# A change to a kernel

A Trainium2 kernel in raw Bass. Each change is traced through the code before it is run; then its result is given, and at the end why.

## The inputs

From the reference program:

~~~python
kernel_name = 'mk_early_fusion_d1_tok_img256_r4_ac461f'
~~~

The reference program's inputs, by name, type and shape:

~~~text
x: float32 [4, 64, 128, 64]
txt: float32 [4, 512, 64]
L0_tok_W: float32 [64, 1152]
L0_attn_ln_gamma: float32 [64]
L0_attn_ln_beta: float32 [64]
L0_attn_Wq: float32 [64, 64]
L0_attn_bq: float32 [64]
L0_attn_Wk: float32 [64, 64]
L0_attn_bk: float32 [64]
L0_attn_Wv: float32 [64, 64]
L0_attn_bv: float32 [64]
L0_attn_Wpos: float32 [64, 64]
L0_attn_u_bias: float32 [4, 16]
L0_attn_v_bias: float32 [4, 16]
L0_attn_Wout: float32 [64, 64]
L0_attn_bout: float32 [64]
L0_ffn_Wq_pk: float32 [64, 512]
L0_ffn_pk_keys: float32 [2, 64, 8, 32]
L0_ffn_Wq: float32 [64, 512]
L0_ffn_keys_table: float32 [32768, 64]
L0_ffn_values_table: float32 [32768, 64]
L0_ffn_Wo: float32 [512, 64]
~~~

## The kernel

This version passes the check below. Parts that the changes do not touch are left out, as marked.

~~~python
from contextlib import ExitStack
import numpy as np
import concourse.bass as bass
from concourse import mybir
F32 = mybir.dt.float32
U32 = mybir.dt.uint32
I32 = mybir.dt.int32
ALU = mybir.AluOpType
ACT = mybir.ActivationFunctionType
AX = mybir.AxisListType
P = 128
B, C, T, V = 4, 64, 128, 64
PATCH, STRIDE = 16, 8
NPATCH = (T + STRIDE - PATCH) // STRIDE + 1
FREQ = PATCH // 2 + 1
D = 64
TXT = 512
S = V * NPATCH + TXT
NT = S // P
NTOK = V * NPATCH // P
H1, DH1 = 4, 16
H2, DH2 = 8, 64
NKEY, TOPK, DKEY = 64, 16, 32
NKV = NKEY * NKEY
EPS = 1e-5
LOWEST = -3.0e38
# ... lines 27 to 35 stand in the diff
    ang = div[:, None] * pos[None, :]
    pe = np.concatenate([np.sin(ang), np.cos(ang)], 0).astype(np.float32)
# ... lines 38 to 40 left out
    rot = np.stack([np.concatenate([f, g], 0) / root for a in (lo, up)
                    for f, g in ((np.cos(a), np.cos(a)), (-np.sin(a), np.sin(a)))], 1).astype(np.float32)
    rot = np.ascontiguousarray(rot.reshape(D, 4, NT, P).transpose(2, 0, 1, 3))
    i, j = np.arange(P)[:, None], np.arange(P + 1)[None, :]
    upper = (j[:, :P] >= i + 2).astype(np.int32)
    seam = (j == i + 1).astype(np.int32)
    future = np.where(j[:, :P] > i, np.float32(LOWEST), np.float32(0)).astype(np.float32)
# ... lines 48 to 62 stand in the diff
    own = t // 4
    if unit[0] == "pk":
# ... lines 65 to 67 left out
def columns_of(unit, g):
    n = S if unit[0] == "rel" else (unit[1] % NT + 1) * P
    return min(n, (g + 1) * BANK) - g * BANK
# ... lines 71 to 88 stand in the diff
            for (before, between), u in zip(slots, units)]
def pipelined(slots):
# ... lines 91 to 93 left out
    for n, (before, u, between) in enumerate(slots):
# ... lines 95 to 110 left out
def steps(after=True):
    order = pipelined([s for r in range(1, NT + 1) for s in row(r, 0, NT + 4 if after else NT)])
    return order + [("wo", NT - 1), ("store", NT - 1)] + ([("carry", NT)] if after else [])
class Plan:
    def __init__(self, order):
        self.order = order
        self.s, self.t, self.exp, self.unit = {}, {}, {}, {}
        self.total = dict.fromkeys(("s", "t", "act", "dve", "unit"), 0)
        s_last, t_last, at = [None] * 4, [None] * 3, 0
        def scores(key, banks):
            self.s[key] = [(self.total["s"] + n, bank, s_last[bank]) for n, bank in enumerate(banks)]
            self.total["s"] += len(banks)
        def turned(key):
# ... lines 124 to 127 left out
        for step in order:
            kind = step[0]
            if kind == "fill":
# ... lines 131 to 133 left out
                if u[0] == "rel":
                    scores(u, [3] + blocks_of(u))
                    at = 0
                else:
                    n = len(blocks_of(u))
                    scores(u, [(at + i) % 4 for i in range(n)])
                    at = (at + n) % 4
            elif kind == "exp":
                u = step[1]
                banks = [use[1] for use in self.s[u]]
# ... lines 144 to 155 left out
            elif kind == "rot":
                scores(step, [0, 1, 2, 3])
                self.total["dve"] += 1
# ... lines 159 to 176 stand in the diff
    def walk_batches(eng, walk):
        walk(OPENING, 0, lambda what, n: n)
# ... lines 179 to 181 left out
    with ExitStack() as ctx:
        def sb(name, shape, dt=F32):
            return ctx.enter_context(nc.sbuf_tensor(name, shape, dt))
        def sem(name):
            return ctx.enter_context(nc.semaphore(name))
        ps = ctx.enter_context(nc.psum_tensor("ps", [P, 8 * BANK], F32))
        S_ps = ps[:, 0:4 * BANK]
        X_ps = ps[:, 3 * BANK:4 * BANK]
        T_ps = [ps[:, (4 + i) * BANK:(5 + i) * BANK] for i in range(3)]
# ... lines 191 to 196 stand in the diff
        v1 = sb("v1", [P, NT, H1, DH1])
        kT = sb("kT", [P, H2 // 2, S + P])
        vT = sb("vT", [P, H2 // 2, P])
        v2 = sb("v2", [P, NT, H2 // 2, 2, DH2])
        union = sb("union", [P, 16384])
# ... lines 202 to 207 stand in the diff
        sim = sb("sim", [P, 2 * H2, NKEY])
        scratch_v = sb("scratch_v", [P, 2048])
# ... lines 210 to 214 left out
        wq2 = sb("wq2", [D, P]); wk2 = sb("wk2", [D, P]); wv = sb("wv", [D, D]); wout = sb("wout", [P, H1, D])
        wpos = sb("wpos", [D, 2, H1, D])
# ... lines 217 to 226 stand in the diff
        wtok_p = v2[0:PATCH].rearrange("p a b e c -> p (a b e c)")[:, 0:C * D]
        h0s = kT[:, 0, 768:1536].rearrange("p (t d) -> p t d", t=NT)
# ... lines 229 to 246 left out
        pkT = union[:, 15872:16384].rearrange("p (a b) -> p a b", a=4)
        best = sb("best", [P, 16, TOPK]); best_i = sb("best_i", [P, 16, TOPK], U32)
        i1s = sb("i1s", [P, H2, TOPK])
        cand = sb("cand", [P, H2, NCAND])
        fin = sb("fin", [P, H2, TOPK]); fin_pos = sb("fin_pos", [P, H2, TOPK], U32)
# ... lines 252 to 259 stand in the diff
        wtok_made = sem("wtok_made"); wtok_out = sem("wtok_out"); wtok_in = sem("wtok_in"); w18_used = sem("w18_used")
        bias_made = sem("bias_made")
        x_in = [sem(f"x_in{i}") for i in range(2)]; emb_made = sem("emb_made"); emb_kept = sem("emb_kept"); tok_made = sem("tok_made"); tok_kept = sem("tok_kept")
        ln_made = sem("ln_made"); xT_made = sem("xT_made"); xT_kept = sem("xT_kept"); xT_stored = sem("xT_stored"); h0_stored = sem("h0_stored"); k_stored = sem("k_stored"); v_stored = sem("v_stored")
        pad_stored = sem("pad_stored"); staged_free = sem("staged_free"); kv_in = sem("kv_in"); h0_used = sem("h0_used"); h0_in = [sem(f"h0_in{i}") for i in range(2)]; k_made = sem("k_made"); k_kept = sem("k_kept"); v_made = sem("v_made"); v_kept = sem("v_kept")
        scores_ready = sem("scores_ready")
        freed = {"act": sem("freed_by_act"), "dve": sem("freed_by_dve")}
        max_ready = sem("max_ready")
        turned = sem("turned")
        turned_kept = sem("turned_kept")
        feat_ready = sem("feat_ready")
        key_half = sem("key_half")
        rot_in = [sem(f"rot_in{i}") for i in range(2)]; xt_in = [sem(f"xt_in{i}") for i in range(2)]
        x2_ready = sem("x2_ready"); band_ready = sem("band_ready")
        exp_asked = sem("exp_asked"); exp_made = sem("exp_made")
# ... lines 275 to 280 stand in the diff
        h0_dram = nc.dram_tensor("h0_scratch", (B * S, D), F32, kind="Internal").ap()
        k_dram = nc.dram_tensor("k_scratch", (D, B * S), F32, kind="Internal").ap()
        v_dram = nc.dram_tensor("v_scratch", (B * S, H1 * DH1), F32, kind="Internal").ap()
# ... lines 284 to 290 stand in the diff
        passed = sem("passed")
        def stand(eng):
            eng.sem_inc(passed, 1)
        block = ctx.enter_context(nc.Block())
        @block.sync
        def _(sp):
            for s in out_done:
                sp.sem_inc(s, 16)
            sp.dma_start(w18, a["w18"]).then_inc(weights_in, 16)
            for dst, name in small:
                sp.dma_start(dst[:], a[name]).then_inc(weights_in, 16)
            for dst, name in rowwise:
                sp.dma_start(dst[:], a[name].partition_broadcast(P)).then_inc(weights_in, 16)
            sp.dma_start(kfeat[0:D, :], a["c_pe"]).then_inc(weights_in, 16)
            for b in range(B):
# ... lines 306 to 312 stand in the diff
            sp.wait_ge(wtok_out, 16)
            for half in range(2):
                sp.dma_start(wtok[half * C:(half + 1) * C, :, :],
                             scratch[half * 8:(half + 1) * 8].rearrange("p c d -> c p d")).then_inc(wtok_in, 16)
            with sp.Fori(0, B // 2) as i:
                for par in range(2):
                    sp.wait_ge(tok_made, i * 2 + par + 1)
# ... lines 320 to 328 left out
            def load_tile(b, t):
                i = t % 2
                if not (isinstance(b, int) and t < 2 and b == 0):
                    sp.wait_ge(feat_ready, b * NT + t + 1)
                    sp.wait_ge(h0_used, b * NT + t - 1)
                sp.dma_start(rot[i][:], a["c_rot"][t % NT]).then_inc(rot_in[i], 16)
                sp.dma_start(xt[i][:], xT_dram[:, bass.ds(b * S + t * P, P + 1)]).then_inc(xt_in[i], 16)
                sp.dma_start(h0[i][:], h0_dram[bass.ds(b * S + t * P, P), :]).then_inc(h0_in[i], 16)
            def load_batch(b):
                sp.dma_start(kfeat[D:P, :], k_dram[:, bass.ds(b * S, S)]).then_inc(kv_in, 16)
                sp.dma_start(v1[:], v_dram[bass.ds(b * S, S), :].rearrange("(t p) (h d) -> p t h d", p=P, h=H1)).then_inc(kv_in, 16)
            def store_tile(b, t):
# ... lines 341 to 360 stand in the diff
                sp.wait_ge(out_done[i], 16 * (B * NT // 2) + 16)
# ... lines 362 to 368 stand in the diff
                pool.wait_ge(xT_kept, b + 1)
                pool.dma_start(xT_dram[:, bass.ds(b * S, S)], xTs).then_inc(xT_stored, 16)
                pool.wait_ge(k_kept, b + 2)
                pool.dma_start(k_dram[:, bass.ds(b * S, S)], kst).then_inc(k_stored, 16)
                pool.wait_ge(v_kept, b + 2)
                pool.dma_start(v_dram[bass.ds(b * S, S), :].rearrange("(t p) (h d) -> p t h d", p=P, h=H1), vst).then_inc(v_stored, 16)
# ... lines 375 to 378 left out
            with pool.Fori(0, B) as b:
                for t in range(NT):
                    pool.wait_ge(index_ready, b * NT + t + 1)
                    stand(pool)
                    for g in range(GROUPS):
                        n = t * GROUPS + g
# ... lines 385 to 394 stand in the diff
            pe.wait_ge(weights_in, 16 * N_LOADS)
            for c in range(C * D // BANK):
# ... lines 397 to 437 left out
            def walk_pe(plan, b, at):
                def score_bank(use):
                    _, _, last = use
                    if last:
                        pe.wait_ge(freed[last[0]], at(last[0], last[1]))
                    elif plan is not OPENING:
                        pe.wait_ge(freed["act"], at("act", 0))
                        pe.wait_ge(freed["dve"], at("dve", 0))
                        stand(pe)
                def turned_bank(key):
                    _, bank, last = plan.t[key]
                    if last is not None:
                        pe.wait_ge(turned_kept, at("t", last + 1))
                    elif plan is not OPENING:
                        pe.wait_ge(turned_kept, at("t", 0))
                    return T_ps[bank]
                def copied(key):
                    pe.wait_ge(turned_kept, at("t", plan.t[key][0] + 1 if key in plan.t else 0))
                def fill_rel(u):
                    _, t, h = u
# ... lines 458 to 464 left out
                    uses = plan.s[u]
# ... lines 466 to 481 left out
                def fill_pk(u):
                    _, t, h = u
# ... lines 484 to 500 left out
                def weigh(u):
# ... lines 502 to 537 left out
                def turn_x(t):
# ... lines 539 to 542 left out
                def both_queries(t):
                    copied(("xT", t))
                    for use, w in ((("qT", t), wqf), (("pkT", t), wpk)):
                        bank = turned_bank(use)
                        for q in range(4):
                            last = pe.matmul(bank[:, q * P:(q + 1) * P], w[:, q * P:(q + 1) * P], x2T[:],
                                             start=True, stop=True)
# ... lines 550 to 568 stand in the diff
                    pe.wait_ge(band_ready, b * (NT * GROUPS) + n + 1)
                    pe.wait_ge(gathered[n % RING], b * (NT * GROUPS // RING * GROUP * 16) + (n // RING + 1) * GROUP * 16)
# ... lines 571 to 584 left out
                def turn_values(t):
# ... lines 586 to 589 left out
                    last.then_inc(turned, 1)
                def output(t):
                    copied(("out", ("pk", t, H2 - 1)))
                    bank = turned_bank(("wo", t))
                    n = DH2 if t % NT == 0 else P
                    for h in range(H2):
# ... lines 596 to 602 stand in the diff
                        (fill_rel if step[1][0] == "rel" else fill_pk)(step[1])
                    elif step[0] in steps_of:
# ... lines 605 to 607 left out
        def _(act):
# ... lines 609 to 630 left out
            def walk_act(plan, b, at):
                def bank_of(key):
                    n, bank, _ = plan.t[key]
                    act.wait_ge(turned, at("t", n + 1))
                    return T_ps[bank]
                def exps(u):
                    i = plan.unit[u] % 2
                    act.wait_ge(max_ready, at("unit", plan.unit[u] + 1))
                    banks = [use[1] for use in plan.s[u]][-len(blocks_of(u)):]
# ... lines 640 to 656 left out
                def half_keys(t):
                    act.wait_ge(scores_ready, at("s", plan.s[("rot", t)][-1][0] + 1))
                    stand(act)
                    for h in range(H1):
                        ins = act.activation(qfeat[D:P, :].rearrange("p (k h i) -> p k h i", k=3, h=H1)[:, :, h, :],
                                             qq[D:P, 0:P].unsqueeze(1).broadcast_to([D, 3, P]), ACT.Copy,
                                             scale=own[D:P, h:h + 1])
# ... lines 664 to 683 stand in the diff
                                   ACT.Copy).then_inc(turned_kept, 1)
                for step in plan.order:
# ... lines 686 to 699 left out
                        copy_bank(step, x2T[:], rows=D, n=P)
                    elif kind == "qT":
# ... lines 702 to 712 stand in the diff
                    elif kind == "index":
                        keep_index(t)
                    elif kind == "mix":
                        keep_mix(*step[1:])
                    elif kind == "mixT":
                        keep_turned_mix(*step[1:])
# ... lines 719 to 725 stand in the diff
        @block.vector
        def _(dve):
            stat_bits = stat[:].bitcast(I32)
            def layer_norm(src, dst, sq, n):
                mean, ssum, var, inv, tmp = (stat[:, k, 0:n] for k in (0, 1, 2, 4, 5))
                half = stat_bits[:, 3, 0:n]
# ... lines 732 to 754 left out
                    dve.tensor_tensor(inv, inv, tmp, ALU.mult)
                    dve.drain()
# ... lines 757 to 769 stand in the diff
                dve.wait_ge(tok_kept, b + 2)
                dve.wait_ge(xT_made, b + 1)
# ... lines 772 to 775 left out
                dve.tensor_tensor(ln_n, ln_n, beta[:].unsqueeze(1).broadcast_to([P, NT, D]), ALU.add).then_inc(ln_made, 1)
                dve.wait_ge(v_made, b + 2)
                dve.tensor_tensor(vst[:, :, :, 0:DH1],
                                  ps[:, 2 * BANK:2 * BANK + NT * D].rearrange("p (t h d) -> p t h d", t=NT, h=H1),
                                  bv[:].rearrange("p (h d) -> p h d", h=H1).unsqueeze(1).broadcast_to([P, NT, H1, DH1]),
# ... lines 781 to 787 stand in the diff
                def copied(key):
                    dve.wait_ge(turned_kept, at("t", plan.t[key][0] + 1))
                def features(t):
                    dve.wait_ge(scores_ready, at("s", plan.s[("rot", t)][-1][0] + 1))
# ... lines 792 to 803 left out
                def greatest(u):
                    kind, t, h = u
                    i = plan.unit[u] % 2
                    uses, blocks = plan.s[u], blocks_of(u)
                    t = t % NT
                    if kind == "rel":
# ... lines 810 to 817 left out
                        uses = uses[1:]
# ... lines 819 to 842 left out
                def after_attention(t):
# ... lines 844 to 848 left out
                    dve.tensor_tensor(h1[t % 4][:], tl_q[:, 0, :], h0[t % 2][:], ALU.add).then_inc(h0_used, 1)
                    dve.drain()
                    layer_norm(h1[t % 4][:].unsqueeze(1), tl_n[:], tl_q[:], 1)
# ... lines 852 to 863 stand in the diff
                        key = ("sim", t)
                        dve.wait_ge(freed["act"], at("act", plan.exp[key] if key in plan.exp else 0))
# ... lines 866 to 900 left out
                def second_top(t, part):
# ... lines 902 to 914 left out
                def soften(t):
# ... lines 916 to 920 left out
                def pick(t, q):
# ... lines 922 to 932 left out
                def weights(t):
                    dve.wait_ge(exp_made, b * NT + t + 1)
                    dve.tensor_reduce(fsum[:], fin[:], AX.X, ALU.add)
# ... lines 936 to 950 stand in the diff
                        greatest(t)
# ... lines 952 to 954 left out
def kernel(**inputs):
# ... lines 956 to 959 left out
    turned = wpos.T.reshape(H1, DH1, D)
# ... lines 961 to 971 left out
    kt, vt = i["L0_ffn_keys_table"], i["L0_ffn_values_table"]
    arrays = {
# ... lines 974 to 980 left out
        "wqf": i["L0_ffn_Wq"], "wpk": i["L0_ffn_Wq_pk"], "wo": stacked(i["L0_ffn_Wo"], H2, 2),
# ... lines 982 to 987 stand in the diff
    nc = bacc.Bacc("TRN2", target_bir_lowering=False, num_devices=1)
# ... lines 989 to 995 left out
~~~

## The check

Each version is built for the chip and then run in the instruction-level simulator with its race detector on. The run must end, and the outputs must be finite and agree with the reference within bounds. A version can fail by a data race, a semaphore race, a deadlock, NaN or inf, wrong values, a read of memory that it has not written, or a refusal by the build. The simulator fills memory that was never written with NaN and refuses most reads of bytes that still belong to an earlier tile. The race detector takes semaphore waits and drains, with what follows from them, as order. Queue order serves between TensorE's matmuls and transposes, except in the row-tile case below; on another engine it does not order a compute instruction's write after an earlier compute instruction's read, whatever the distance. It also counts as data races, when nothing orders them, two engines on one PSUM bank and 32-partition quadrant, reads included; two matmuls from different row tiles of one tiling mode into one bank and quadrant; and two Pool instructions in which different Q7 cores both read or both write the same 16 partitions, the cores being counted from each operand's start partition. A wait on an engine's compute instruction covers its earlier compute instructions. Most reads of SBUF or PSUM bytes last written under another tensor's name are refused, padding included.

## Change 1, to the kernel above

~~~diff
--- before.py
+++ after.py
@@ -27,9 +27,15 @@
 BANK = 512
 SPANS = [(r0, TOPK // (r0 + 1)) for r0 in range(TOPK)]
 NCAND = sum(n for _, n in SPANS)
-RING = 4
+RING = 2
 GROUP = 16
-GROUPS = P // GROUP
+ND = 2
+NG = H2 - ND
+PAIRS = NG // 2
+GROUPS = P * NG * TOPK // P // GROUP
+CHUNKS = NKV // P
+PIECES = 8
+HALF = 8
 def shape_constants():
     div = np.exp(np.arange(0, D, 2, dtype=np.float32) * np.float32(-np.log(10000.0) / D)).astype(np.float64)
     pos = np.arange(S, dtype=np.float64)
@@ -48,15 +54,18 @@
     own = np.zeros((P, 3, H1), np.float32)
     for h in range(H1):
         own[D + h * DH1:D + (h + 1) * DH1, :, h] = 1.0 / root
-    iota = np.tile(np.arange(NCAND, dtype=np.float32), (P, 1))
-    offs = np.tile(np.repeat(np.arange(H2, dtype=np.float32) * NKV, TOPK), (P, 1))
+    offs = np.tile(np.repeat(np.where(np.arange(H2) < NG, np.arange(H2), 0).astype(np.float32) * NKV, TOPK), (P, 1))
+    t = np.arange(P)[:, None]
+    dense = np.concatenate([t // 32 == np.arange(4), t // TOPK == np.arange(8), t % 32 == np.arange(32),
+                            t % TOPK == np.arange(TOPK), t // TOPK % 2 * CHUNKS, np.tile(np.arange(P), (P, 1))],
+                           1).astype(np.float32)
     p, f = np.arange(PATCH)[None, :], np.arange(FREQ)[:, None]
     t = 2 * np.pi * f * p / PATCH
     dft = (np.concatenate([np.cos(t), -np.sin(t)], 0) / np.sqrt(float(PATCH))).astype(np.float32)
     return {"c_pe": pe, "c_rot": rot, "c_upper": upper, "c_seam": seam, "c_future": future,
-            "c_own": own.reshape(P, 3 * H1), "c_iota": iota, "c_offs": offs, "c_dft": dft,
+            "c_own": own.reshape(P, 3 * H1), "c_offs": offs, "c_dft": dft,
             "c_ident": np.eye(P, dtype=np.float32),
-            "c_head": np.repeat(np.eye(H2, dtype=np.float32), TOPK, 0)}
+            "c_head": np.repeat(np.eye(H2, dtype=np.float32), TOPK, 0), "c_dense": dense}
 SELECT_PARTS = 8
 def blocks_of(unit):
     t = unit[1] % NT
@@ -71,18 +80,19 @@
 def row(r, first, limit):
     units = [("rel", r + 2, h) for h in range(H1)] + [("pk", r - 1, h) for h in range(H2)]
     slots = [
-        ([("top", r + 1, 0), ("top", r + 1, 1), ("band", r - 1, 6)], [("mix", r - 1, 6)]),
-        ([("top", r + 1, 2), ("top", r + 1, 3), ("band", r - 1, 7)], [("mixT", r - 1, 6), ("mix", r - 1, 7)]),
-        ([("next", r + 1, 0), ("next", r + 1, 1), ("next", r + 1, 2)], [("mixT", r - 1, 7), ("wo", r - 2)]),
-        ([("next", r + 1, 3), ("cand", r + 1), ("store", r - 2), ("band", r, 0)], [("turnv", r - 1), ("q", r + 3), ("mix", r, 0)]),
-        ([("rot", r + 3), ("second", r + 1, 0), ("band", r, 1)], [("mixT", r, 0), ("mix", r, 1)]),
-        ([("second", r + 1, 1), ("soft", r + 1)], [("mixT", r, 1), ("wout", r + 2)]),
-        ([("ln", r + 2), ("band", r, 2)], [("mix", r, 2)]),
-        ([("pick", r + 1, 0), ("band", r, 3)], [("xT", r + 2), ("mixT", r, 2), ("mix", r, 3)]),
-        ([("pick", r + 1, 1)], [("qT", r + 2), ("mixT", r, 3)]),
-        ([("sim", r + 2), ("pick", r + 1, 2), ("band", r, 4)], [("mix", r, 4)]),
-        ([("pick", r + 1, 3), ("weigh", r + 1), ("band", r, 5)], [("mixT", r, 4), ("mix", r, 5)]),
-        ([], [("mixT", r, 5), ("index", r + 1)]),
+        ([("top", r + 1, 0), ("top", r + 1, 1), ("lows", r, 0), ("hot", r, 0, 0)], [("mixT", r - 1, 4)]),
+        ([("top", r + 1, 2), ("top", r + 1, 3), ("band", r - 1, 5), ("build", r, 0, 0)], [("mix", r - 1, 5)]),
+        ([("next", r + 1, 0), ("next", r + 1, 1), ("next", r + 1, 2), ("hot", r, 0, 1)], [("mixT", r - 1, 5), ("wo", r - 2)]),
+        ([("next", r + 1, 3), ("cand", r + 1), ("store", r - 2), ("band", r, 0), ("build", r, 0, 1)],
+         [("turnv", r - 1), ("q", r + 3), ("mix", r, 0)]),
+        ([("rot", r + 3), ("second", r + 1, 0)], [("apply", r, 0), ("mixT", r, 0)]),
+        ([("second", r + 1, 1), ("soft", r + 1), ("lows", r, 1), ("hot", r, 1, 0), ("band", r, 1)], [("wout", r + 2), ("mix", r, 1)]),
+        ([("ln", r + 2), ("build", r, 1, 0)], [("mixT", r, 1)]),
+        ([("pick", r + 1, 0), ("hot", r, 1, 1), ("band", r, 2)], [("xT", r + 2), ("mix", r, 2)]),
+        ([("pick", r + 1, 1), ("build", r, 1, 1)], [("qT", r + 2), ("mixT", r, 2)]),
+        ([("sim", r + 2), ("pick", r + 1, 2), ("band", r, 3)], [("apply", r, 1), ("mix", r, 3)]),
+        ([("pick", r + 1, 3), ("weigh", r + 1)], [("mixT", r, 3)]),
+        ([("band", r, 4)], [("index", r + 1), ("mix", r, 4)]),
     ]
     ok = lambda s: first <= s[1] < limit
     return [([s for s in before if ok(s)], u if ok(u) else None, [s for s in between if ok(s)])
@@ -159,18 +169,17 @@
                 for bank in range(4):
                     s_last[bank] = ("dve", self.total["dve"])
                 at = 0
-            elif kind == "sim":
-                banks = [at, (at + 1) % 4]
-                at = (at + 2) % 4
-                scores(step, banks)
-                for bank in banks:
+            elif kind in ("sim", "build"):
+                scores(step, [0, 1, 2, 3])
+                for bank in range(4):
                     self.total["act"] += 1
                     s_last[bank] = ("act", self.total["act"])
                 self.exp[step] = self.total["act"]
+                at = 0
             elif kind == "qT":
                 turned(step)
                 turned(("pkT", step[1]))
-            elif kind in ("q", "wo", "wout", "xT", "index", "turnv", "mix", "mixT"):
+            elif kind in ("q", "wo", "wout", "xT", "index", "turnv", "mix", "mixT", "apply"):
                 turned(step)
 def program(nc, a, out):
     OPENING, BATCH, LAST = Plan(opening()), Plan(steps()), Plan(steps(after=False))
@@ -191,6 +200,7 @@
         small_ps = ps[:, 7 * BANK:8 * BANK]
         iota_ps = small_ps[:, 0:NCAND]
         cand_i = small_ps[:, 64:64 + H2 * NCAND].rearrange("p (h c) -> p h c", h=H2)
+        lo_ps, hi_ps, w_ps = (small_ps[:, 464 + i * TOPK:464 + (i + 1) * TOPK] for i in range(3))
         kfeat = sb("kfeat", [P, S])
         xt = [sb(f"xt{i}", [D, P + 1]) for i in range(2)]
         h0 = [sb(f"h0{i}", [P, D]) for i in range(2)]
@@ -202,6 +212,9 @@
         xin = [union[:, i * T * V:(i + 1) * T * V] for i in range(2)]
         rows = [union[:, r * 2048:(r + 1) * 2048].rearrange("p (s d) -> p s d", s=GROUP) for r in range(RING)]
         work = union[:, 8192:8192 + 4 * S]
+        table = union[:, 4096:8192].rearrange("p (c d) -> p c d", d=P)
+        masked = union[:, 13056:14336]
+        low = union[:, 13056:14080].rearrange("p (g l) -> p g l", g=HALF)
         probs = [work[:, i * S:(i + 1) * S] for i in range(2)]
         probsT = work[:, 2 * S:3 * S]
         mixed = [work[:, 3 * S + i * P:3 * S + (i + 1) * P] for i in range(2)]
@@ -217,10 +230,10 @@
         bq2 = sb("bq2", [P, 1]); uv2 = sb("uv2", [P, 1]); bk2 = sb("bk2", [P, 1]); bquv = sb("bquv", [P, 1])
         bv = sb("bv", [P, D]); bout = sb("bout", [P, D]); gamma = sb("gamma", [P, D]); beta = sb("beta", [P, D])
         wqf = sb("wqf", [D, H2 * DH2]); wpk = sb("wpk", [D, 2 * H2 * DKEY]); wo = sb("wo", [P, H2, D])
-        keys = sb("keys", [P, 4, 4 * NKEY])
+        keys = sb("keys", [P, 4, NKEY])
         ident = sb("ident", [P, P]); rot = [sb(f"rot{i}", [D, 4, P]) for i in range(2)]
         upper = sb("upper", [P, P], I32); seam = sb("seam", [P, P + 1], I32); future = sb("future", [P, P])
-        own = sb("own", [P, 3 * H1]); iota = sb("iota", [P, NCAND]); offs = sb("offs", [P, H2 * TOPK])
+        own = sb("own", [P, 3 * H1]); dense = sb("dense", [P, 61 + P]); offs = sb("offs", [P, H2 * TOPK])
         head = sb("head", [P, H2])
         dft = sb("dft", [2 * FREQ, PATCH])
         w18 = kT[0:2 * FREQ].rearrange("p a b -> p (a b)")[:, 0:C * D]
@@ -252,8 +265,14 @@
         picked = sb("picked", [P, H2 * TOPK])
         fsum = sb("fsum", [P, H2])
         weight = sb("weight", [P, H2, TOPK])
-        index = [sb(f"index{i}", [P, P], U32) for i in range(2)]
-        weightT = [sb(f"weightT{i}", [P, P]) for i in range(2)]
+        index = [sb(f"index{i}", [P, NG * TOPK], U32) for i in range(2)]
+        weightT = [sb(f"weightT{i}", [P, NG * TOPK]) for i in range(2)]
+        drawn = sb("drawn", [P, ND * TOPK], U32); drawn_w = sb("drawn_w", [P, ND * TOPK]); chunk = sb("chunk", [P, ND * TOPK], U32)
+        high = union[:, 15872:16384].rearrange("p (g c) -> p g c", g=HALF)
+        spread = sb("spread", [P, CHUNKS, P])
+        own_q, own_a = dense[:, 0:4], dense[:, 4:12]
+        pick_q, pick_a = dense[:, 12:44], dense[:, 44:60]
+        odd, iota = dense[:, 60:61], dense[:, 61:61 + P]
         band = [sb(f"band{i}", [P, GROUP + 1, 4 * H2]) for i in range(2)]
         outt = [sb(f"outt{i}", [P, D]) for i in range(2)]
         weights_in = sem("weights_in"); consts_set = sem("consts_set")
@@ -275,6 +294,9 @@
         weight_ready = sem("weight_ready"); index_ready = sem("index_ready")
         gathered = [sem(f"gathered{i}") for i in range(RING)]
         rows_free = sem("rows_free")
+        hot_ready = sem("hot_ready")
+        table_in = [sem(f"table_in{i}") for i in range(PIECES)]
+        table_free = sem("table_free")
         out_made = sem("out_made")
         out_done = [sem(f"out_done{i}") for i in range(2)]
         xT_dram = nc.dram_tensor("xT_scratch", (D, B * S + 1), F32, kind="Internal").ap()
@@ -284,7 +306,7 @@
         scratch = nc.dram_tensor("wtok_scratch", (PATCH, C, D), F32, kind="Internal").ap()
         small = [(wq2, "wq2"), (wk2, "wk2"), (wv, "wv"), (wout, "wout"), (wo, "wo"), (wpos, "wpos"), (wqf, "wqf"), (wpk, "wpk"),
                  (bq2, "bq2"), (uv2, "uv2"), (bk2, "bk2"), (ident, "c_ident"), (upper, "c_upper"),
-                 (seam, "c_seam"), (future, "c_future"), (own, "c_own"), (iota, "c_iota"), (offs, "c_offs"),
+                 (seam, "c_seam"), (future, "c_future"), (own, "c_own"), (dense, "c_dense"), (offs, "c_offs"),
                  (dft, "c_dft"), (head, "c_head")]
         rowwise = [(bv, "bv"), (bout, "bout"), (gamma, "gamma"), (beta, "beta")]
         N_LOADS = 1 + len(small) + len(rowwise) + 1 + B + 4
@@ -306,7 +328,7 @@
                 sp.dma_start(txts[:, b], a["txt"][b].rearrange("(t p) d -> p t d", p=P)).then_inc(weights_in, 16)
             sp.wait_ge(consts_set, 1)
             for q in range(4):
-                sp.dma_start(keys[q * DKEY:(q + 1) * DKEY, :, q * NKEY:(q + 1) * NKEY],
+                sp.dma_start(keys[q * DKEY:(q + 1) * DKEY],
                              a["keys"][:, q].rearrange("l d k -> d l k")).then_inc(weights_in, 16)
             sp.wait_ge(wtok_made, 1)
             sp.dma_start(scratch.rearrange("p c d -> p (c d)"), wtok_p).then_inc(wtok_out, 16)
@@ -341,20 +363,35 @@
                 sp.wait_ge(out_made, b * NT + t + 1)
                 sp.dma_start(out[bass.ds(b, 1), t * P:(t + 1) * P, :].rearrange("b p d -> (b p) d"),
                              outt[t % 2][:]).then_inc(out_done[t % 2], 16)
+            def load_table(b, t, e):
+                n = ND * t + e
+                for i in range(PIECES):
+                    c = slice(i * CHUNKS // PIECES, (i + 1) * CHUNKS // PIECES)
+                    if not (isinstance(b, int) and b == 0 and n == 0):
+                        sp.wait_ge(table_free, b * (NT * ND * PIECES) + (n - 1) * PIECES + i + 1)
+                    sp.dma_start(table[:, c, :], a["kvd"][e][:, c, :]).then_inc(table_in[i], 16)
             def walk_sp(plan, b, at):
                 if plan is OPENING:
                     load_batch(0)
-                    for t in range(5):
+                    load_table(0, 0, 0)
+                    for t in range(4):
                         load_tile(0, t)
+                    load_table(0, 0, 1)
+                    load_tile(0, 4)
+                    load_table(0, 1, 0)
                     return
                 for r in range(1, NT + 1):
                     if r > 1:
                         store_tile(b, r - 2)
+                    if plan is BATCH or r < NT:
+                        load_table(b, r, 1)
                     if plan is BATCH and r == NT - 3:
                         sp.wait_ge(turned_kept, at("t", plan.t[("out", ("rel", NT - 1, H1 - 1))][0] + 1))
                         load_batch(b + 1)
                     if plan is BATCH or r + 4 < NT:
                         load_tile(b, r + 4)
+                    if plan is BATCH or r + 1 < NT:
+                        load_table(b, r + 1, 0)
                 store_tile(b, NT - 1)
             walk_batches(sp, walk_sp)
             for i in range(2):
@@ -362,7 +399,7 @@
         @block.gpsimd
         def _(pool):
             pool.wait_ge(consts_set, 1)
-            pool.dma_start(xT_dram[:, B * S:B * S + 1], keys[0:D, 0, 200:201], allow_slow_non_contiguous=True).then_inc(pad_stored, 16)
+            pool.dma_start(xT_dram[:, B * S:B * S + 1], band[0][0:D, 0, 0:1], allow_slow_non_contiguous=True).then_inc(pad_stored, 16)
             with pool.Fori(0, B) as b:
                 pool.wait_ge(tok_kept, b + 2)
                 pool.dma_start(h0_dram[bass.ds(b * S, S), :].rearrange("(t p) d -> p t d", p=P), h0s).then_inc(h0_stored, 16)
@@ -385,10 +422,10 @@
                         pool.wait_ge(rows_free, b * (NT * GROUPS) + n + 1)
                         stand(pool)
                         for s in range(GROUP):
-                            token = g * GROUP + s
+                            at = g % PAIRS * 2 * GROUP + g // PAIRS * GROUP + s
                             pool.indirect_dma_start(
                                 rows[n % RING][:, s, :], None, a["kv"],
-                                bass.IndirectOffsetOnAxis(index[t % 2][:, token:token + 1], 0),
+                                bass.IndirectOffsetOnAxis(index[t % 2][:, at:at + 1], 0),
                             ).then_inc(gathered[n % RING], 16)
         @block.tensor
         def _(pe):
@@ -550,19 +587,58 @@
                         last.then_inc(turned, 1)
                 def similar(t):
                     copied(("pkT", t))
-                    for half, use in enumerate(plan.s[("sim", t)]):
+                    uses = plan.s[("sim", t)]
+                    for use in uses:
                         score_bank(use)
-                        for q in range(2):
-                            c = use[1] * BANK + q * 4 * NKEY
-                            last = pe.matmul(S_ps[:, c:c + 4 * NKEY], pkT[:, 2 * half + q, :], keys[:, 2 * half + q, :],
-                                             start=True, stop=True)
-                        last.then_inc(scores_ready, 1)
+                    stand(pe)
+                    for q in range(4):
+                        for i, (_, bank, _) in enumerate(uses):
+                            r = slice(i * DKEY, (i + 1) * DKEY)
+                            c = bank * BANK + q * NKEY
+                            last = pe.matmul(S_ps[:, c:c + NKEY], pkT[r, q, :], keys[r, q, :], start=True, stop=True)
+                            if q == 3:
+                                last.then_inc(scores_ready, 1)
                 def turn_index(t):
                     pe.wait_ge(weight_ready, b * NT + t + 1)
                     bank = turned_bank(("index", t))
                     stand(pe)
-                    pe.transpose(bank[:, 0:P], picked[:], ident[:])
-                    pe.transpose(bank[:, P:2 * P], weight[:].rearrange("p h k -> p (h k)"), ident[:]).then_inc(turned, 1)
+                    for kind in range(2):
+                        for p in range(PAIRS):
+                            c = (kind * PAIRS + p) * 32
+                            pe.matmul(bank[:, c:c + 32], masked[:, (kind * PAIRS + p) * P:(kind * PAIRS + p + 1) * P], pick_q,
+                                      start=True, stop=True)
+                    for kind in range(2):
+                        for e in range(ND):
+                            c = (kind * ND + e) * TOPK
+                            m = (2 * PAIRS + kind * ND + e) * P
+                            last = pe.matmul(bank[:, 2 * NG * TOPK + c:2 * NG * TOPK + c + TOPK], masked[:, m:m + P], pick_a,
+                                             start=True, stop=True)
+                    last.then_inc(turned, 1)
+                def build(t, e, half):
+                    pe.wait_ge(hot_ready, b * (NT * ND * 2) + (t * ND + e) * 2 + half + 1)
+                    uses = plan.s[("build", t, e, half)]
+                    for use in uses:
+                        score_bank(use)
+                    stand(pe)
+                    for g in range(HALF):
+                        for i, (_, bank, _) in enumerate(uses):
+                            r = slice(i * 32, (i + 1) * 32)
+                            c = bank * BANK + g * 2 * CHUNKS
+                            last = pe.matmul(S_ps[:, c:c + 2 * CHUNKS], low[r, g, :], high[r, g, :], start=True, stop=True)
+                            if g == HALF - 1:
+                                last.then_inc(scores_ready, 1)
+                def apply(t, e):
+                    n = t * ND + e
+                    pe.wait_ge(freed["act"], at("act", plan.exp[("build", t, e, 1)]))
+                    bank = turned_bank(("apply", t, e))
+                    stand(pe)
+                    for i in range(PIECES):
+                        pe.wait_ge(table_in[i], b * (NT * ND * 16) + (n + 1) * 16)
+                        for c in range(i * CHUNKS // PIECES, (i + 1) * CHUNKS // PIECES):
+                            last = pe.matmul(bank[:, 0:P], table[:, c, :], spread[:, c, :], start=(c == 0), stop=(c == CHUNKS - 1))
+                        if i < PIECES - 1:
+                            last.then_inc(table_free, 1)
+                    last.then_inc(turned, 1)
                 def mix(t, g):
                     n = t * GROUPS + g
                     bank = turned_bank(("mix", t, g))
@@ -596,7 +672,7 @@
                         last = pe.matmul(bank[:, h * D:(h + 1) * D], raw2[0:n, h, :], wo[0:n, h, :], start=True, stop=True)
                     last.then_inc(turned, 1)
                 steps_of = {"turn": turn, "pv": weigh, "q": queries, "rot": rotate, "wout": project,
-                            "xT": turn_x, "qT": both_queries, "sim": similar, "index": turn_index, "mix": mix,
+                            "xT": turn_x, "qT": both_queries, "sim": similar, "index": turn_index, "build": build, "apply": apply, "mix": mix,
                             "mixT": turn_mix, "turnv": turn_values, "wo": output}
                 for step in plan.order:
                     if step[0] == "fill":
@@ -664,20 +740,40 @@
                     ins.then_inc(key_half, 1)
                 def keep_index(t):
                     bank = bank_of(("index", t))
-                    act.activation(index[t % 2][:], bank[:, 0:P], ACT.Copy).then_inc(index_ready, 1)
-                    act.activation(weightT[t % 2][:], bank[:, P:2 * P], ACT.Copy).then_inc(turned_kept, 1)
+                    n, m = NG * TOPK, ND * TOPK
+                    act.activation(index[t % 2][:], bank[:, 0:n], ACT.Copy).then_inc(index_ready, 1)
+                    act.activation(weightT[t % 2][:], bank[:, n:2 * n], ACT.Copy)
+                    act.activation(drawn[:], bank[:, 2 * n:2 * n + m], ACT.Copy)
+                    act.activation(drawn_w[:], bank[:, 2 * n + m:2 * n + 2 * m], ACT.Copy).then_inc(turned_kept, 1)
+                def keep_build(t, e, half):
+                    to = spread[:].rearrange("p c (i a h g) -> p i c a h g", i=4, a=2, h=2)
+                    for i, (n, bank, _) in enumerate(plan.s[("build", t, e, half)]):
+                        act.wait_ge(scores_ready, at("s", n + 1))
+                        act.activation(to[:, i, :, :, half, :],
+                                       S_ps[:, bank * BANK:(bank + 1) * BANK].rearrange("p (g a c) -> p c a g", g=HALF, a=2),
+                                       ACT.Copy).then_inc(freed["act"], 1)
+                def keep_applied(t, e):
+                    o = bank_of(("apply", t, e))
+                    act.sem_inc(table_free, 1)
+                    tile = t if t <= NT else t % NT
+                    q = PAIRS + e // 2
+                    keys_at, values_at = (slice(0, D), slice(D, P)) if e % 2 == 0 else (slice(D, P), slice(0, D))
+                    act.activation(kT[keys_at, q, tile * P:(tile + 1) * P], o[keys_at, 0:P], ACT.Copy)
+                    act.activation(vT[values_at, q, :], o[values_at, 0:P], ACT.Copy).then_inc(turned_kept, 1)
                 def keep_mix(t, g):
                     bank = bank_of(("mix", t, g))
                     act.activation(mixed[g % 2], bank[:, 0:P], ACT.Copy).then_inc(turned_kept, 1)
                     act.sem_inc(rows_free, 1)
                 def keep_turned_mix(t, g):
-                    o = bank_of(("mixT", t, g))[:, 0:P].rearrange("p (k q e) -> p q e k", q=H2 // 2, e=2)
+                    o = bank_of(("mixT", t, g))[:, 0:P].rearrange("p (r q e) -> p e q r", q=4, e=2)
                     tile = t if t <= NT else t % NT
-                    at_k, at_v = tile * P + g * GROUP, g * GROUP
-                    act.activation(kT[0:D, :, at_k:at_k + GROUP], o[0:D, :, 0, :], ACT.Copy)
-                    act.activation(kT[D:P, :, at_k:at_k + GROUP], o[D:P, :, 1, :], ACT.Copy)
-                    act.activation(vT[D:P, :, at_v:at_v + GROUP], o[D:P, :, 0, :], ACT.Copy)
-                    act.activation(vT[0:D, :, at_v:at_v + GROUP], o[0:D, :, 1, :], ACT.Copy).then_inc(turned_kept, 1)
+                    p, r0 = g % PAIRS, g // PAIRS * GROUP
+                    to_k = kT[:, p, tile * P:(tile + 1) * P].rearrange("p (q r) -> p q r", q=4)[:, :, r0:r0 + GROUP]
+                    to_v = vT[:, p, :].rearrange("p (q r) -> p q r", q=4)[:, :, r0:r0 + GROUP]
+                    act.activation(to_k[0:D], o[0:D, 0], ACT.Copy)
+                    act.activation(to_k[D:P], o[D:P, 1], ACT.Copy)
+                    act.activation(to_v[D:P], o[D:P, 0], ACT.Copy)
+                    act.activation(to_v[0:D], o[0:D, 1], ACT.Copy).then_inc(turned_kept, 1)
                 def keep_values(t):
                     act.activation(v2[:, t % NT],
                                    bank_of(("turnv", t)).rearrange("p (q e d) -> p q e d", q=H2 // 2, e=2),
@@ -702,11 +798,15 @@
                         copy_bank(step, q2T[t % 4][:].rearrange("p a b -> p (a b)"), scale=DH2 ** -0.5)
                         copy_bank(("pkT", t), pkT.rearrange("p a b -> p (a b)"))
                     elif kind == "sim":
-                        flat = sim[:].rearrange("p l k -> p (l k)")
-                        for half, (n, bank, _) in enumerate(plan.s[step]):
+                        for i, (n, bank, _) in enumerate(plan.s[step]):
                             act.wait_ge(scores_ready, at("s", n + 1))
-                            act.activation(flat[:, half * BANK:(half + 1) * BANK], S_ps[:, bank * BANK:(bank + 1) * BANK],
+                            act.activation(sim[:].rearrange("p (q i) k -> p q i k", i=4)[:, :, i, :],
+                                           S_ps[:, bank * BANK:bank * BANK + 4 * NKEY].rearrange("p (q k) -> p q k", q=4),
                                            ACT.Copy).then_inc(freed["act"], 1)
+                    elif kind == "build":
+                        keep_build(*step[1:])
+                    elif kind == "apply":
+                        keep_applied(*step[1:])
                     elif kind == "soft":
                         act.wait_ge(exp_asked, b * NT + t + 1)
                         act.activation(fin[:], fin[:], ACT.Exp).then_inc(exp_made, 1)
@@ -719,7 +819,11 @@
                     elif kind == "turnv":
                         keep_values(t)
                     elif kind == "carry":
-                        act.activation(kT[:, :, 0:6 * GROUP], kT[:, :, S:S + 6 * GROUP], ACT.Copy)
+                        last = PAIRS - 1
+                        act.activation(kT[:, 0:last, 0:P], kT[:, 0:last, S:S + P], ACT.Copy)
+                        act.activation(kT[:, last, 0:P].rearrange("p (q r) -> p q r", q=4)[:, :, 0:GROUP],
+                                       kT[:, last, S:S + P].rearrange("p (q r) -> p q r", q=4)[:, :, 0:GROUP], ACT.Copy)
+                        act.activation(kT[:, PAIRS:, 0:P], kT[:, PAIRS:, S:S + P], ACT.Copy)
                     elif kind == "wo":
                         copy_bank(step, pko[:].rearrange("p h d -> p (h d)"))
             walk_batches(act, walk_act)
@@ -757,13 +861,12 @@
                 dve.tensor_tensor(dst, dst, inv.unsqueeze(2).broadcast_to([P, n, D]), ALU.mult)
                 dve.drain()
             dve.memset(ps[:, 4 * BANK:7 * BANK], 0.0)
-            dve.drain()
-            dve.memset(keys[:], 0.0).then_inc(consts_set, 1)
+            for i in range(2):
+                dve.memset(band[i][:], 0.0)
+            dve.drain().then_inc(consts_set, 1)
             dve.sem_inc(v_kept, 1)
             dve.sem_inc(feat_ready, 2)
             dve.sem_inc(rows_free, RING)
-            for i in range(2):
-                dve.memset(band[i][:], 0.0)
             dve.wait_ge(weights_in, 16 * N_LOADS)
             dve.tensor_tensor(bquv[:], bq2[:], uv2[:], ALU.add).then_inc(bias_made, 1)
             with dve.Fori(0, B) as b:
@@ -781,7 +884,7 @@
                                   ALU.add).then_inc(v_kept, 1)
             dve.memset(qfeat[0:D, 2 * H1 * P:3 * H1 * P], 0.0)
             dve.wait_ge(k_kept, B + 1)
-            dve.tensor_copy(iota_ps, iota[:])
+            dve.tensor_copy(iota_ps, iota[:, 0:NCAND])
             dve.drain()
             dve.memset(qfeat[0:D, 2 * H1 * P:3 * H1 * P], 0.0)
             def walk_dve(plan, b, at):
@@ -852,12 +955,13 @@
                     dve.drain().then_inc(x2_ready, 1)
                 def fill_band(t, g):
                     n = t * GROUPS + g
+                    c = g % PAIRS * 2 * GROUP + g // PAIRS * GROUP
                     dve.wait_ge(turned_kept, at("t", plan.t[("index", t)][0] + 1 if ("index", t) in plan.t else 0))
                     if plan is not OPENING or n > 1:
                         dve.wait_ge(rows_free, b * (NT * GROUPS) + n + RING - 1)
                     stand(dve)
                     dve.tensor_tensor(band[g % 2][:, 0:GROUP, 3 * H2:4 * H2],
-                                      weightT[t % 2][:, g * GROUP:(g + 1) * GROUP].unsqueeze(2).broadcast_to([P, GROUP, H2]),
+                                      weightT[t % 2][:, c:c + GROUP].unsqueeze(2).broadcast_to([P, GROUP, H2]),
                                       head[:].unsqueeze(1).broadcast_to([P, GROUP, H2]), ALU.mult).then_inc(band_ready, 1)
                 def top(t, part):
                     if part == 0:
@@ -936,15 +1040,56 @@
                     dve.drain()
                     dve.reciprocal(fsum[:], fsum[:])
                     dve.drain()
-                    dve.tensor_tensor(weight[:], fin[:], fsum[:].unsqueeze(2).broadcast_to([P, H2, TOPK]),
-                                      ALU.mult).then_inc(weight_ready, 1)
+                    dve.tensor_tensor(weight[:], fin[:], fsum[:].unsqueeze(2).broadcast_to([P, H2, TOPK]), ALU.mult)
+                    before = ("build", t - 1, ND - 1, 1)
+                    if t:
+                        dve.wait_ge(scores_ready, at("s", plan.s[before][-1][0] + 1 if before in plan.s else 0))
+                    dve.drain()
+                    n, m = PAIRS * P, ND * P
+                    flat = weight[:].rearrange("p h k -> p (h k)")
+                    for kind, src in enumerate((picked, flat)):
+                        dve.tensor_tensor(masked[:, kind * n:(kind + 1) * n].rearrange("p (g q k) -> p g q k", g=PAIRS, q=4),
+                                          src[:, 0:NG * TOPK].rearrange("p (g k) -> p g k", g=PAIRS).unsqueeze(2)
+                                          .broadcast_to([P, PAIRS, 4, 32]),
+                                          own_q.unsqueeze(1).unsqueeze(3).broadcast_to([P, PAIRS, 4, 32]), ALU.mult)
+                        last = dve.tensor_tensor(masked[:, 2 * n + kind * m:2 * n + (kind + 1) * m]
+                                                 .rearrange("p (e a k) -> p e a k", e=ND, a=8),
+                                                 src[:, NG * TOPK:].rearrange("p (e k) -> p e k", e=ND).unsqueeze(2)
+                                                 .broadcast_to([P, ND, 8, TOPK]),
+                                                 own_a.unsqueeze(1).unsqueeze(3).broadcast_to([P, ND, 8, TOPK]), ALU.mult)
+                    last.then_inc(weight_ready, 1)
+                def lows(t, e):
+                    dve.wait_ge(turned_kept, at("t", plan.t[("index", t)][0] + 1 if ("index", t) in plan.t else 0))
+                    stand(dve)
+                    if e == 0:
+                        dve.tensor_scalar(chunk[:], drawn[:], 7, None, ALU.logical_shift_right)
+                    dve.drain()
+                    own_part = slice(e * TOPK, (e + 1) * TOPK)
+                    dve.scalar_tensor_tensor(out=lo_ps, in0=chunk[:, own_part], scalar=-float(P), in1=drawn[:, own_part],
+                                             op0=ALU.mult, op1=ALU.add)
+                    dve.tensor_tensor(hi_ps, chunk[:, own_part], odd.broadcast_to([P, TOPK]), ALU.add)
+                    dve.tensor_copy(w_ps, drawn_w[:, own_part])
+                    dve.drain()
+                def hot(t, e, half):
+                    n = (e * 2 + half) - 1
+                    before = ("build", t, n // 2, n % 2) if n >= 0 else ("build", t - 1, ND - 1, 1)
+                    dve.wait_ge(scores_ready, at("s", plan.s[before][-1][0] + 1 if before in plan.s else 0))
+                    stand(dve)
+                    g = slice(half * HALF, (half + 1) * HALF)
+                    dve.tensor_tensor(high[:], iota[:, 0:2 * CHUNKS].unsqueeze(1).broadcast_to([P, HALF, 2 * CHUNKS]),
+                                      hi_ps[:, g].unsqueeze(2).broadcast_to([P, HALF, 2 * CHUNKS]), ALU.is_equal)
+                    dve.tensor_tensor(low, iota.unsqueeze(1).broadcast_to([P, HALF, P]),
+                                      lo_ps[:, g].unsqueeze(2).broadcast_to([P, HALF, P]), ALU.is_equal)
+                    dve.drain()
+                    dve.tensor_tensor(high[:], high[:], w_ps[:, g].unsqueeze(2).broadcast_to([P, HALF, 2 * CHUNKS]),
+                                      ALU.mult).then_inc(hot_ready, 1)
                 def store(t):
                     copied(("wo", t))
                     heads_sum(pko, sum2[:, :, 0:t % NT // 4 + 1], inv2, H2, tl_o[:])
                     dve.wait_ge(out_done[t % 2], b * (NT // 2) * 16 + 16 * (t // 2) + 16)
                     dve.tensor_tensor(outt[t % 2][:], tl_o[:], h1[t % 4][:], ALU.add).then_inc(out_made, 1)
                 steps_of = {"rot": features, "ln": after_attention, "top": top, "next": next_top, "cand": candidates,
-                            "second": second_top, "soft": soften, "pick": pick, "weigh": weights, "store": store, "band": fill_band}
+                            "second": second_top, "soft": soften, "pick": pick, "weigh": weights, "lows": lows, "hot": hot, "store": store, "band": fill_band}
                 for step in plan.order:
                     kind, t = step[:2]
                     if kind == "fill":
@@ -982,6 +1127,8 @@
         "keys": i["L0_ffn_pk_keys"].transpose(0, 2, 3, 1).reshape(4, 4, DKEY, NKEY),
         "kv": np.concatenate([np.concatenate([x[h * NKV:(h + 1) * NKV] for x in ((kt, vt) if h % 2 == 0 else (vt, kt))], 1)
                               for h in range(H2)], 0),
+        "kvd": np.stack([np.concatenate([x[h * NKV:(h + 1) * NKV] for x in ((kt, vt) if h % 2 == 0 else (vt, kt))], 1)
+                         .reshape(CHUNKS, P, P).transpose(1, 0, 2) for h in range(NG, H2)]),
         **shape_constants(),
     }
     arrays = {k: np.ascontiguousarray(v) for k, v in arrays.items()}
~~~

### Trace

1. Hunks in order.
 - Constants: RING 2, ND 2, NG 6, PAIRS 3, GROUPS 6, CHUNKS 32, PIECES 8, HALF 8.
 - `c_iota` gives way to `c_dense`; `offs` is zero for heads 6 and 7.
 - `row` gets new lows, hot, build and apply entries. Plan: "sim" and "build" take banks 0-3, and "apply" takes a T bank.
 - Views: lo/hi/w in bank 7; `table`, `masked`, `low` and `high` in `union`; new `spread`, `drawn`, `chunk`; smaller `keys`, `index`, `weightT`.
 - Semaphores `hot_ready`, `table_in[8]`, `table_free`. SP: `load_table`. Pool: pad source and gather column.
 - PE: `similar`, `turn_index`, `build`, `apply`. ACT: keeps for these, the `mixT` layout, and "carry".
 - DVE: memsets, band columns, `weights`, `lows`, `hot`. Host: `kvd`.

2. Sizes. NPATCH = 16, S = 1536, NT = 12. GROUPS = 128*96/128/16 = 6. `work` is 8192..14336 and `mixed` ends at 8192+4608+256 = 13056. `masked` holds 768+512 = 1280 columns, up to 14336. `low` is 8*128 = 1024 from 13056, and `high` is 8*64 = 512. NCAND = 50, so `cand_i` ends at 464 and three 16-column views end at 512. `dense` is 4+8+32+16+1+128 = 189 = 61+128. All of these fit.

3. Do the row-tiled matmuls collide? In `similar` and `build`, row tile i writes only bank i, since the uses are banks 0..3. Two row tiles never share a bank. All four banks are waited on by `score_bank` before the first matmul. In `build`, c reaches 7*64+64 = 512, one bank. Sim output bank i, column q*64 goes to `(q i)`, matching the former block-diagonal order. `keys` rows are fully written by four DMAs of [32,4,64], so dropping the memset leaves nothing unwritten.

4. Index turn. The output row is (quarter, head of pair, k), with columns p*32+j. The gather column for g=4 is 1*32+16+s: pair 1, second half. `head` picks row//16 = 2q+e, and `o` is read as `(r q e)`. The token is q*32+r0+r, with r0 = g//3*16, which agrees with `to_k`. Drawn columns: index 192..224, weights 224..256; ACT reads the same ranges.

5. Dense heads. lo = drawn-128*chunk and hi = chunk+32a. The product over 32 partitions gives [l,(a c)] per g, and `spread` stores token i*32+a*16+half*8+g. `kvd` is [l,c,d], so `apply` yields [d, token]. Head 6 has keys in 0:D and head 7 in D:P, as `keep_applied` takes them. Each DVE instruction has at most one PSUM input.

6. Could `high` overwrite `pkT` while it is read? The pkT write (slot 8 between) follows ACT's keep of build(r,1,1), which waits for its matmuls. The next `hot` follows top(r+2,0), whose `dve.wait_ge(freed["act"], ...plan.exp[key]...)` covers sim(r+2). Closed both ways.

7. Could `low` overwrite `masked`? `lows` waits for `turned_kept` of index t. In the other direction `weights` waits for build(t-1,1,1), slot 8 before slot 10. `drawn` is rewritten at slot 11, after keep_build(r,1,1) in slot 8, which follows the DVE reads through `hot_ready`. Ordered.

8. `spread`: keep_build(r,1,0) in slot 6 follows keep_applied(r,0) in slot 4, which waits for the accumulation. `apply` waits `freed["act"]` for half 1, which covers half 0. `vT` pair 3 is written from slot 4 on, after keep_values(r-1) in slot 3.

9. Table semaphores. Load n piece i waits (n-1)*8+i+1. PE gives 7 increments and ACT the eighth. PE's next apply waits for an ACT increment issued after that eighth one, so they cannot mix. Per batch 24*8 = 192 and 24*16 = 384 match the bases. SP order: load(r,1) after apply(r,0) in slot 4, load_tile(r+4) after ln(r+2) in slot 6, load(r+1,0) after slot 9. Opening: table 0 and tiles 0-3 are issued before apply(0,0). No cycle appears.

10. Ring of two. `rows_free` starts at 2. Gather n=2 waits for 3, after keep_mix 0. Band n waits n+1, which is mix n-2 done. `gathered` grows to 4*9216 = 36864. The pad DMA reads `band[0]` column 0 after memset, drain and `consts_set`; later band writes touch only 24:32.

11. Carry at the batch end. Which groups of tile 12 are in `kT` then? Row 12 contains mixT(12,0) in slot 4, mixT(12,1) in slot 6, mixT(12,2) in slot 8 and mixT(12,3) in slot 10. Slot 11 has only `("mix", r, 4)`. `("mixT", r - 1, 4)` in slot 0 would need row 13, and `steps` runs `range(1, NT + 1)`. So groups 0..3 are stored: pair 0 whole, pairs 1 and 2 with r0 = 0 only. The old table placed mixT(r,5) in its last slot and the old carry copied exactly 6*GROUP, confirming this count.

12. The new carry has last = 2 and runs `act.activation(kT[:, 0:last, 0:P], kT[:, 0:last, S:S + P], ACT.Copy)`. It copies pairs 0 and 1 whole. For pair 1, columns S+32q+16..S+32q+31 are read, the group 4 target, not yet stored. The next line copies only the first halves of pair 2, so it fits five stored groups, while the schedule stores four.

13. Did anything else write those bytes in batch 0? `keep_applied` writes pair 3. mixT(12,1) writes the first halves only. Tile indices up to 11 stay below S. The visible early views are `h0s` (pair 0, 768:1536) and `w18` (columns 0:256 of the flattened row), which miss flat columns 3200..3327. The views in lines 229 to 246 are left out, so an alias there cannot be excluded. No printed memset covers `kT`.

14. Would the value matter? Next batch row 1 slot 0 does mixT(0,4) into tile 0, before pk(0,h) in slots 4 on, so the wrong copy is overwritten. The result is not altered; the fault is the read itself, NaN-filled memory, at the end of batch 0.

15. Weighing. Semaphores, banks and layouts close. The mismatch in steps 11-13 happens on every schedule and would be met first, as a read of never-written `kT` bytes by the carry. The remaining doubt is an unseen early view over those columns. The forecast is a refusal of that read.

Verdict before the run: it reads memory that it has not written, or goes out of bounds (chance of passing: 40 in 100).

### Result

The version read memory that it had not written, or went out of bounds.

~~~text
RuntimeError: Attempt to read data for sbuf tensor kT (id: 12) accessed memory that's partially uninitialized
~~~

## Trying a fix

Steps 11 to 13 found it: the refused `kT` read is the carry's, where `last = PAIRS - 1` counts pair 1 as whole though its group 4 is unstored. The repair must copy pair 0 whole, first halves of pairs 1 and 2, and pair 3 as before.

~~~diff
--- before.py
+++ after.py
@@ -820,8 +820,9 @@
                         keep_values(t)
                     elif kind == "carry":
-                        last = PAIRS - 1
+                        last = 1
                         act.activation(kT[:, 0:last, 0:P], kT[:, 0:last, S:S + P], ACT.Copy)
-                        act.activation(kT[:, last, 0:P].rearrange("p (q r) -> p q r", q=4)[:, :, 0:GROUP],
-                                       kT[:, last, S:S + P].rearrange("p (q r) -> p q r", q=4)[:, :, 0:GROUP], ACT.Copy)
+                        for p in range(last, PAIRS):
+                            act.activation(kT[:, p, 0:P].rearrange("p (q r) -> p q r", q=4)[:, :, 0:GROUP],
+                                           kT[:, p, S:S + P].rearrange("p (q r) -> p q r", q=4)[:, :, 0:GROUP], ACT.Copy)
                         act.activation(kT[:, PAIRS:, 0:P], kT[:, PAIRS:, S:S + P], ACT.Copy)
                     elif kind == "wo":
~~~

The carry now reads exactly the bytes that groups 0 to 3 and both dense heads stored in tile 12. Groups 4 and 5 reach tile 0 through `mixT` in the next batch's row 1, before its `pk` units. One extra ACT copy adds no semaphore count and keeps the same access shape. The doubt left is a fault that first shows in a later batch or in the comparison, such as a race over `union`; passing is more likely. Chance of passing: 77 in 100.

The patched version passed the check.

The run, in the simulator and not on a chip, confirms that the narrowed carry removes the refused read and the check found no second fault behind it. The patch cures the fault: the copies match what tile 12 holds, the `mixT` schedule stays as the change set it, and no wait is added. It adds one ACT copy. The schedule is another place to mend, storing group 4 before the carry; that was not run.

## Why change 1 failed

The rule that decides the case is the stated check, which refuses a read of memory that the version has not written; which bytes those are is arithmetic in the code. Before the change, table and carry agreed: six groups stored, `6 * GROUP` columns copied.

Only the checker objects. The stray values land in tile 0 and are overwritten before `pk` of tile 0 reads them, by the printed table.

The trace in hindsight. The forecast was right. Steps 11 and 12 decided it.

Step 13 is false in "`w18` (columns 0:256 of the flattened row)". C is 64 and D is 64, so `C*D` is 4096. `w18` does cover flat columns 3200 to 3327, but only on `2 * FREQ` = 18 partitions, leaving 110 unwritten, so the finding holds.

Step 11 is false in "Slot 11 has only `("mix", r, 4)`". It also lists `("index", r + 1)`, and 13 is below the limit 16; no `mixT` is there, so the count of four stands.

Step 13 left open an alias in lines left out. The refusal shows that none fills all of those bytes, and the patched version passes without reading them.

To carry over. When a software-pipelined table is rearranged, recount which stores of the extra tile finish before the batch-end carry, and match each copied slice to them. Evaluate aliased extents such as `C*D` with the real constants, partitions included.
